# A change to a kernel

A Trainium2 kernel in raw Bass. Each change is traced through the code before it is run; then its result is given, and at the end why.

## The kernel

This version passes the check below.

~~~python
from contextlib import ExitStack
import numpy as np
import concourse.bass as bass
from concourse import mybir
F32 = mybir.dt.float32
F32R = mybir.dt.float32r
I32 = mybir.dt.int32
ALU = mybir.AluOpType
ACT = mybir.ActivationFunctionType
TABLES = 26
FEATURES = TABLES + 1
SLOTS = 32
COLUMNS = 14
PAIR_PARTS = 4
HOT = (1, 7, 13, 16, 19, 21, 23, 25)
GATHERED = tuple(i for i in range(TABLES) if i not in HOT)
GATHERS = len(GATHERED) // 2
GROUPS = tuple(range(min(4, GATHERS - n)) for n in range(0, GATHERS, 4))
EARLY = (2, 4)
FEATURE_OF = (0, *(1 + i for i in HOT), *(1 + i for i in GATHERED))
def pair_places():
    for k in range(4):
        for g in range(SLOTS):
            for i in range(PAIR_PARTS):
                c = 4 * i + k
                if g >= FEATURES or c >= COLUMNS:
                    yield 32 * k + g, i, None, False
                elif c + 1 <= g <= c + 13:
                    yield 32 * k + g, i, (c, g), False
                elif c + 14 < FEATURES and g != c + 14:
                    yield 32 * k + g, i, (min(g, c + 14), max(g, c + 14)), True
                else:
                    yield 32 * k + g, i, None, False
def dlrm_program(nc, ids, table_starts, gathered_tables, hot_ids, hot_tables, dense, w_dense, w_pairs, w2, columns,
                 late_rows, y):
    batch, dim = dense.shape
    P = 128
    tiles, units, unit = batch // P, 2, 64
    hidden1, hidden2 = w_pairs.shape[2], w2.shape[1]
    n1, n2 = hidden1 // P, hidden2 // P
    quads = 8
    halves = unit // 4 // quads
    n_hot = len(HOT)
    hot_rows = [next(r for r in range(P, 0, -1) if table.shape[0] % r == 0) for table in hot_tables]
    hot_parts = [table.shape[0] // r for table, r in zip(hot_tables, hot_rows)]
    max_parts = max(hot_parts)
    n_groups = len(GROUPS)
    ring = 6
    hot_list = [(n, c) for n in range(n_hot) for c in range(hot_parts[n])]
    act_share = [i for i, (n, c) in enumerate(hot_list) if c % 4 == 3]
    assert halves == 2 and n_groups == 3 and hidden1 == 512 and 1 + n_hot + 2 * GATHERS == FEATURES
    with ExitStack() as ctx:
        def sbuf(name, shape, dt=F32):
            return ctx.enter_context(nc.sbuf_tensor(name, shape, dt))
        def psum(name, shape):
            return ctx.enter_context(nc.psum_tensor(name, shape, F32))
        def sem(name):
            return ctx.enter_context(nc.semaphore(name))
        ids_sb = sbuf("ids_sb", [P, tiles * units, GATHERS], I32)
        starts_sb = sbuf("starts_sb", [P, GATHERS], I32)
        row_at = sbuf("row_at", [P, tiles * units, GATHERS], I32)
        rows = sbuf("rows", [P, tiles * units, GATHERS, dim])
        dense_rows = sbuf("dense_rows", [P, tiles, dim])
        whole_t = sbuf("whole_t", [P, 1 + n_hot, batch])
        features_t = sbuf("features_t", [P, P, SLOTS])
        pairs = sbuf("pairs", [P, 2, PAIR_PARTS, P])
        late_sb = sbuf("late_sb", [P, PAIR_PARTS], I32)
        w_pairs_sb = sbuf("w_pairs_sb", [P, PAIR_PARTS, hidden1])
        w_dense_sb = sbuf("w_dense_sb", [P, 2, hidden1])
        w_dense_sum = sbuf("w_dense_sum", [P, hidden1])
        w2_sb = sbuf("w2_sb", [P, n1, hidden2])
        columns_sb = sbuf("columns_sb", [P, n1 + n2 + n2])
        b1_sb, b2_sb, w3_sb = columns_sb[:, 0:n1], columns_sb[:, n1:n1 + n2], columns_sb[:, n1 + n2:n1 + 2 * n2]
        hidden1_t = sbuf("hidden1_t", [P, n1, P])
        hidden2_t = sbuf("hidden2_t", [P, n2, P])
        y_row = sbuf("y_row", [1, batch])
        ident = sbuf("ident", [P, P])
        row_ids = sbuf("row_ids", [P, n_hot, max_parts])
        hot_ids_sb = sbuf("hot_ids_sb", [P, n_hot, batch], I32)
        table_sb = sbuf("table_sb", [P, n_hot, max_parts * dim])
        table_hi = sbuf("table_hi", [P, 3, max_parts * dim], F32R)
        table_lo = sbuf("table_lo", [P, 3, max_parts * dim], F32R)
        distance = sbuf("distance", [P, batch])
        one_hot = sbuf("one_hot", [P, ring, batch], F32R)
        turn_ps = psum("turn_ps", [P, 3, 512])
        gram_ps = psum("gram_ps", [P, 2, quads, P])
        dense_ps = psum("dense_ps", [P, 512])
        ids_in, dense_in, rows_found = sem("ids_in"), sem("dense_in"), sem("rows_found")
        hot_in = [sem(f"hot_in{n}") for n in range(n_hot)]
        weights_in = sem("weights_in")
        w_dense_summed, start_zeroed = sem("w_dense_summed"), sem("start_zeroed")
        ident_zeroed, ident_made, row_ids_made = sem("ident_zeroed"), sem("ident_made"), sem("row_ids_made")
        hi_made, lo_made, distance_made = sem("hi_made"), sem("lo_made"), sem("distance_made")
        one_hot_dve, one_hot_act = sem("one_hot_dve"), sem("one_hot_act")
        one_hot_used, whole_made, dense_turned = sem("one_hot_used"), sem("whole_made"), sem("dense_turned")
        rows_in = [[sem(f"rows_in{at}_{n}") for n in range(n_groups)] for at in range(tiles * units)]
        turned = [[sem(f"turned{u}{n}") for n in range(n_groups)] for u in range(units)]
        placed_act, placed_dve, whole_placed = sem("placed_act"), sem("placed_dve"), sem("whole_placed")
        last_placed = sem("last_placed")
        gram_done, pairs_plain, pairs_whole = sem("gram_done"), sem("pairs_plain"), sem("pairs_whole")
        layer1_done, layer1_out = sem("layer1_done"), sem("layer1_out")
        layer2_done, layer2_out = sem("layer2_done"), sem("layer2_out")
        layer3_done, y_out, y_stored = sem("layer3_done"), sem("y_out"), sem("y_stored")
        n_weight_loads = 5
        act_groups, dve_groups = range(0, n_groups, 2), range(1, n_groups, 2)
        slots = features_t[:, :, :].rearrange("p b s -> p s b")
        flat_features = features_t[:, :, :].rearrange("p b s -> p (b s)")
        quad_rows = 3 * SLOTS + FEATURES
        def wait_placed(engine, t, u, n):
            if n in act_groups:
                engine.wait_ge(placed_act, (t * units + u) * len(act_groups) + n // 2 + 1)
            else:
                engine.wait_ge(placed_dve, (t * units + u) * len(dve_groups) + n // 2 + 1)
        def place(copy, u, n):
            slot = 1 + n_hot + 8 * n
            count = 2 * len(GROUPS[n])
            src = turn_ps[:, n, 0:count * unit].rearrange("p (s b) -> p s b", b=unit)
            return copy(slots[:, slot:slot + count, u * unit:(u + 1) * unit], src)
        def pair_block(t, u, half, j, k, first, count):
            at = FEATURES * j + first + k
            src = gram_ps[32 * j:32 * j + FEATURES, half, :, at:at + 4 * (count - 1) + 1:4].rearrange("p q i -> p i q")
            b = u * unit + half * quads * 4 + j
            return pairs[32 * k:32 * k + FEATURES, t % 2, 0:count, b:b + 4 * (quads - 1) + 1:4], src
        def hot_bank(n):
            return gram_ps[:, n % 2, 0:4, :].rearrange("p q c -> p (q c)")
        layer1_at = [dense_ps[:, m * P:(m + 1) * P] for m in range(n1)]
        layer2_at = [dense_ps[:, m * P:(m + 1) * P] for m in range(n2)]
        layer3_at = dense_ps[0:1, n2 * P:(n2 + 1) * P]
        last_layer1_at = [*(turn_ps[:, g, 0:P] for g in range(n_groups)), gram_ps[:, 0, 0, :]]
        last_layer2_at = [gram_ps[:, 0, 4, :], gram_ps[:, 1, 0, :]]
        last_layer3_at = gram_ps[0:1, 1, 4, :]
        y_line = y.rearrange("(o b) c -> o (b c)", o=1)
        with nc.Block() as block:
            @block.sync
            def _(sp):
                sp.dma_start(ids_sb[:, :, :], ids).then_inc(ids_in, 16)
                sp.dma_start(starts_sb[:, :], table_starts).then_inc(ids_in, 16)
                for n, table in enumerate(hot_tables):
                    sp.dma_start(hot_ids_sb[:, n, :], hot_ids[n:n + 1, :].broadcast_to([P, batch])).then_inc(hot_in[n], 16)
                    if n > 0:
                        sp.dma_start(table_sb[0:hot_rows[n], n, 0:hot_parts[n] * dim],
                                     table.rearrange("(p c) d -> p (c d)", c=hot_parts[n])).then_inc(hot_in[n], 16)
                sp.dma_start(late_sb[:, :], late_rows).then_inc(weights_in, 16)
                sp.dma_start(w_dense_sb[:, :, :], w_dense.rearrange("c p n -> p c n")).then_inc(weights_in, 16)
                sp.dma_start(w_pairs_sb[:, :, :], w_pairs).then_inc(weights_in, 16)
                sp.dma_start(w2_sb[:, :, :], w2.rearrange("(c p) n -> p c n", p=P)).then_inc(weights_in, 16)
                with sp.Fori(0, tiles) as t:
                    sp.wait_ge(y_out, t + 1)
                    sp.dma_start(y_line[:, bass.ds(t * P, P)], y_row[0:1, bass.ds(t * P, P)]).then_inc(y_stored, 16)
                sp.wait_ge(y_stored, 16 * tiles)
            @block.gpsimd
            def _(pool):
                nc.gpsimd.memset(ident[:, :], 0.0).then_inc(ident_zeroed, 1)
                for n in range(n_hot):
                    nc.gpsimd.iota(row_ids[:, n, 0:hot_parts[n]], pattern=[[1, hot_parts[n]]], base=0,
                                   channel_multiplier=hot_parts[n], allow_small_or_imprecise_dtypes=True).then_inc(row_ids_made, 1)
                pool.wait_ge(ident_zeroed, 1)
                nc.gpsimd.affine_select(out=ident[:, :], in_=ident[:, :], compare_op=ALU.not_equal, fill=1.0,
                                        base=0, pattern=[[-1, P]], channel_multiplier=1).then_inc(ident_made, 1)
                pool.wait_ge(rows_found, 1)
                for t in range(tiles):
                    for u in range(units):
                        for n, group in enumerate(GROUPS):
                            for m in group:
                                at = t * units + u
                                pool.indirect_dma_start(rows[:, at, 4 * n + m, :], None, gathered_tables,
                                                        bass.IndirectOffsetOnAxis(ap=row_at[:, at, 4 * n + m:4 * n + m + 1], axis=0)
                                                        ).then_inc(rows_in[at][n], 16)
            @block.scalar
            def _(act):
                act.dma_start(table_sb[0:hot_rows[0], 0, 0:hot_parts[0] * dim],
                              hot_tables[0].rearrange("(p c) d -> p (c d)", c=hot_parts[0])).then_inc(hot_in[0], 16)
                act.dma_start(dense_rows[:, :, :], dense.rearrange("(t p) d -> p t d", p=P)).then_inc(dense_in, 16)
                act.dma_start(columns_sb[:, :], columns).then_inc(weights_in, 16)
                def place_groups(t, u):
                    if t >= 1:
                        act.wait_ge(gram_done, ((t - 1) * units + u + 1) * halves)
                    for n in act_groups:
                        act.wait_ge(turned[u][n], t + 1)
                        place(act.copy, u, n).then_inc(placed_act, 1)
                def one_hot_part(i):
                    n, c = hot_list[i]
                    r = hot_rows[n]
                    if i >= ring:
                        act.wait_ge(one_hot_used, i - ring + 1)
                    if act_share.index(i) >= 1:
                        act.wait_ge(one_hot_act, act_share.index(i))
                    nc.scalar.activation(distance[0:r, :], hot_ids_sb[0:r, n, :], ACT.Abs, scale=-1.0,
                                         bias=row_ids[0:r, n, c:c + 1]).then_inc(distance_made, 1)
                    act.wait_ge(distance_made, act_share.index(i) + 1)
                    nc.scalar.activation(one_hot[0:r, i % ring, :], distance[0:r, :], ACT.Relu, scale=-1.0,
                                         bias=1.0).then_inc(one_hot_act, 1)
                def high_part(n):
                    act.wait_ge(hot_in[n], 32)
                    if n >= 3:
                        act.wait_ge(one_hot_used, sum(hot_parts[:n - 2]))
                    r, c = hot_rows[n], hot_parts[n] * dim
                    nc.scalar.activation(table_hi[0:r, n % 3, 0:c], table_sb[0:r, n, 0:c], ACT.Copy).then_inc(hi_made, 1)
                def copy_whole(n):
                    act.wait_ge(one_hot_used, sum(hot_parts[:n + 1]))
                    if n == n_hot - 1:
                        act.copy(features_t[:, :, n_hot], hot_bank(n)[:, 0:P]).then_inc(last_placed, 1)
                    nc.scalar.activation(whole_t[:, n + 1, :], hot_bank(n), ACT.Copy).then_inc(whole_made, 1)
                high_part(0)
                act.wait_ge(dense_turned, 1)
                nc.scalar.activation(whole_t[:, 0, :], turn_ps[:, 0, :], ACT.Copy).then_inc(whole_made, 1)
                high_part(1)
                act.wait_ge(row_ids_made, n_hot)
                for n in range(n_hot):
                    share = [i for i in act_share if hot_list[i][0] == n]
                    one_hot_part(share[0])
                    if n >= 1:
                        copy_whole(n - 1)
                    if n + 2 < n_hot:
                        high_part(n + 2)
                    for i in share[1:]:
                        one_hot_part(i)
                    if n - 1 in EARLY:
                        act.wait_ge(start_zeroed, 1)
                        place_groups(0, EARLY.index(n - 1))
                copy_whole(n_hot - 1)
                act.wait_ge(weights_in, 16 * n_weight_loads)
                def plain_pairs(t, u, half):
                    act.wait_ge(gram_done, (t * units + u) * halves + half + 1)
                    for j in range(4):
                        for k in range(4):
                            last = act.copy(*pair_block(t, u, half, j, k, 0, len(range(k, COLUMNS, 4))))
                        last.then_inc(pairs_plain, 1)
                def layer1_relu(t, at):
                    for m in range(n1):
                        if t < tiles - 1:
                            act.wait_ge(layer1_done, (t + 1) * n1)
                        else:
                            act.wait_ge(layer1_done, t * n1 + m + 1)
                        nc.scalar.activation(hidden1_t[:, m, :], at[m], ACT.Relu, bias=b1_sb[:, m:m + 1]).then_inc(layer1_out, 1)
                def layer2_relu(t, at):
                    act.wait_ge(layer2_done, t + 1)
                    for m in range(n2):
                        nc.scalar.activation(hidden2_t[:, m, :], at[m], ACT.Relu, bias=b2_sb[:, m:m + 1]).then_inc(layer2_out, 1)
                def results(t, at):
                    act.wait_ge(layer3_done, t + 1)
                    nc.scalar.activation(y_row[0:1, t * P:(t + 1) * P], at, ACT.Copy).then_inc(y_out, 1)
                for t in range(tiles):
                    plain_pairs(t, 0, 0)
                    if t >= 2:
                        results(t - 2, layer3_at)
                    if t >= 1:
                        place_groups(t, 1)
                    plain_pairs(t, 0, 1)
                    if t >= 1:
                        layer1_relu(t - 1, layer1_at)
                    plain_pairs(t, 1, 0)
                    if t + 1 < tiles:
                        place_groups(t + 1, 0)
                    plain_pairs(t, 1, 1)
                    if t >= 1:
                        layer2_relu(t - 1, layer2_at)
                layer1_relu(tiles - 1, last_layer1_at)
                results(tiles - 2, layer3_at)
                layer2_relu(tiles - 1, last_layer2_at)
                results(tiles - 1, last_layer3_at)
            @block.vector
            def _(dve):
                nc.vector.memset(features_t[:, :, FEATURES:SLOTS], 0.0).then_inc(start_zeroed, 1)
                nc.vector.memset(pairs[:, :, :, :], 0.0).then_inc(start_zeroed, 1)
                dve.wait_ge(ids_in, 32)
                starts = starts_sb[:, :].rearrange("p (o g) -> p o g", o=1).broadcast_to([P, tiles * units, GATHERS])
                nc.vector.tensor_tensor(row_at[:, :, :], ids_sb[:, :, :], starts, ALU.add).then_inc(rows_found, 1)
                dve.wait_ge(row_ids_made, n_hot)
                def place_whole(t, u):
                    dve.wait_ge(gram_done, ((t - 1) * units + u + 1) * halves)
                    b = t * P + u * unit
                    nc.vector.tensor_copy(slots[:, 0:1 + n_hot, u * unit:(u + 1) * unit],
                                          whole_t[:, :, b:b + unit]).then_inc(whole_placed, 1)
                def place_groups(t, u):
                    if t >= 1:
                        dve.wait_ge(gram_done, ((t - 1) * units + u + 1) * halves)
                    for n in dve_groups:
                        dve.wait_ge(turned[u][n], t + 1)
                        place(nc.vector.tensor_copy, u, n).then_inc(placed_dve, 1)
                def low_part(n):
                    r, c = hot_rows[n], hot_parts[n] * dim
                    dve.wait_ge(hi_made, n + 1)
                    nc.vector.tensor_tensor(table_lo[0:r, n % 3, 0:c], table_sb[0:r, n, 0:c],
                                            table_hi[0:r, n % 3, 0:c].bitcast(F32), ALU.subtract).then_inc(lo_made, 1)
                low_part(0)
                for i, (n, c) in enumerate(hot_list):
                    r = hot_rows[n]
                    if c == 0:
                        dve.wait_ge(hot_in[n], 32)
                    if i not in act_share:
                        if i >= ring:
                            dve.wait_ge(one_hot_used, i - ring + 1)
                        nc.vector.tensor_scalar(one_hot[0:r, i % ring, :], hot_ids_sb[0:r, n, :], row_ids[0:r, n, c:c + 1],
                                                None, ALU.is_equal).then_inc(one_hot_dve, 1)
                    if c == 1 and n + 1 < n_hot:
                        low_part(n + 1)
                    if c == 4 and n - 1 in EARLY:
                        dve.wait_ge(start_zeroed, 1)
                        place_groups(0, EARLY.index(n - 1))
                dve.wait_ge(weights_in, 16 * n_weight_loads)
                nc.vector.tensor_tensor(w_dense_sum[:, :], w_dense_sb[:, 0, :], w_dense_sb[:, 1, :], ALU.add).then_inc(w_dense_summed, 1)
                dve.wait_ge(whole_made, n_hot)
                nc.vector.tensor_copy(slots[:, 0:n_hot, :], whole_t[:, 0:n_hot, 0:P]).then_inc(whole_placed, 1)
                dve.wait_ge(whole_made, 1 + n_hot)
                def late_pairs(t, u, half):
                    for j in range(4):
                        dve.wait_ge(pairs_plain, ((t * units + u) * halves + half) * 4 + j + 1)
                        for k in range(4):
                            count = len(range(k, FEATURES - COLUMNS, 4))
                            dst, src = pair_block(t, u, half, j, k, COLUMNS, count)
                            late = late_sb[32 * k:32 * k + FEATURES, 0:count].rearrange("p (i o) -> p i o", o=1)
                            last = nc.vector.copy_predicated(dst, late.broadcast_to([FEATURES, count, quads]), src)
                    last.then_inc(pairs_whole, 1)
                for t in range(tiles):
                    if t >= 1:
                        place_whole(t, 1)
                    late_pairs(t, 0, 0)
                    if t >= 1:
                        place_groups(t, 1)
                    late_pairs(t, 0, 1)
                    if t + 1 < tiles:
                        place_whole(t + 1, 0)
                    late_pairs(t, 1, 0)
                    if t + 1 < tiles:
                        place_groups(t + 1, 0)
                    late_pairs(t, 1, 1)
            @block.tensor
            def _(pe):
                def transpose_groups(t, u):
                    for n, group in enumerate(GROUPS):
                        pe.wait_ge(rows_in[t * units + u][n], 16 * len(group))
                        for m in group:
                            last = nc.tensor.transpose(turn_ps[:, n, m * P:(m + 1) * P], rows[:, t * units + u, 4 * n + m, :], ident[:, :])
                        last.then_inc(turned[u][n], 1)
                def products(t, u):
                    if t == 0:
                        pe.wait_ge(whole_placed, 1)
                        pe.wait_ge(last_placed, 1)
                    else:
                        pe.wait_ge(whole_placed, 1 + (t - 1) * units + u + 1)
                    for n in range(n_groups):
                        wait_placed(pe, t, u, n)
                    for half in range(halves):
                        if t + u > 0:
                            pe.wait_ge(pairs_whole, (t * units + u - 1) * halves + half + 1)
                        for q in range(quads):
                            b = u * unit + (half * quads + q) * 4
                            last = nc.tensor.matmul(gram_ps[0:quad_rows, half, q, 0:4 * FEATURES],
                                                    flat_features[:, b * SLOTS:b * SLOTS + quad_rows],
                                                    features_t[:, b:b + 4, 0:FEATURES], start=True, stop=True)
                        last.then_inc(gram_done, 1)
                def layer1_dense(t, m, at):
                    nc.tensor.matmul(at[m], w_dense_sum[:, m * P:(m + 1) * P], whole_t[:, 0, t * P:(t + 1) * P], start=True, stop=False)
                def layer1_pairs(t, m, at):
                    pe.wait_ge(pairs_whole, (t + 1) * units * halves)
                    for i in range(PAIR_PARTS):
                        last = nc.tensor.matmul(at[m], w_pairs_sb[:, i, m * P:(m + 1) * P], pairs[:, t % 2, i, :],
                                                start=False, stop=(i == PAIR_PARTS - 1))
                    last.then_inc(layer1_done, 1)
                def layer2(t, at):
                    pe.wait_ge(layer1_out, (t + 1) * n1)
                    for m in range(n2):
                        for i in range(n1):
                            last = nc.tensor.matmul(at[m], w2_sb[:, i, m * P:(m + 1) * P],
                                                    hidden1_t[:, i, :], start=(i == 0), stop=(i == n1 - 1))
                    last.then_inc(layer2_done, 1)
                def layer3(t, at):
                    pe.wait_ge(layer2_out, (t + 1) * n2)
                    for i in range(n2):
                        last = nc.tensor.matmul(at, w3_sb[:, i:i + 1], hidden2_t[:, i, :], start=(i == 0), stop=(i == n2 - 1))
                    last.then_inc(layer3_done, 1)
                pe.wait_ge(ident_made, 1)
                pe.wait_ge(dense_in, 16)
                for t in range(tiles):
                    last = nc.tensor.transpose(turn_ps[:, 0, t * P:(t + 1) * P], dense_rows[:, t, :], ident[:, :])
                last.then_inc(dense_turned, 1)
                for i, (n, c) in enumerate(hot_list):
                    r = hot_rows[n]
                    if c == 0:
                        pe.wait_ge(lo_made, n + 1)
                        if n >= 2:
                            pe.wait_ge(whole_made, n)
                    if i in act_share:
                        pe.wait_ge(one_hot_act, act_share.index(i) + 1)
                    else:
                        pe.wait_ge(one_hot_dve, i + 1 - len([a for a in act_share if a < i]))
                    nc.tensor.matmul(hot_bank(n), table_hi[0:r, n % 3, c * dim:(c + 1) * dim],
                                     one_hot[0:r, i % ring, :], start=(c == 0), stop=False)
                    nc.tensor.matmul(hot_bank(n), table_lo[0:r, n % 3, c * dim:(c + 1) * dim],
                                     one_hot[0:r, i % ring, :], start=False, stop=(c == hot_parts[n] - 1)).then_inc(one_hot_used, 1)
                    if c == hot_parts[n] - 1 and n in EARLY:
                        u = EARLY.index(n)
                        pe.wait_ge(whole_made, 1)
                        if u == 1:
                            for g in range(n_groups):
                                wait_placed(pe, 0, 0, g)
                        transpose_groups(0, u)
                pe.wait_ge(whole_made, 1 + n_hot)
                pe.wait_ge(w_dense_summed, 1)
                for t in range(tiles):
                    products(t, 0)
                    if t >= 2:
                        layer3(t - 2, layer3_at)
                    if t >= 1:
                        transpose_groups(t, 1)
                        if t >= 2:
                            pe.wait_ge(y_out, t - 1)
                        for m in range(n1):
                            layer1_dense(t - 1, m, layer1_at)
                            layer1_pairs(t - 1, m, layer1_at)
                    products(t, 1)
                    if t + 1 < tiles:
                        transpose_groups(t + 1, 0)
                    if t >= 1:
                        layer2(t - 1, layer2_at)
                pe.wait_ge(pairs_whole, tiles * units * halves - 1)
                for m in range(n1):
                    layer1_dense(tiles - 1, m, last_layer1_at)
                for m in range(n1):
                    layer1_pairs(tiles - 1, m, last_layer1_at)
                layer3(tiles - 2, layer3_at)
                for i in range(n1):
                    pe.wait_ge(layer1_out, (tiles - 1) * n1 + i + 1)
                    for m in range(n2):
                        last = nc.tensor.matmul(last_layer2_at[m], w2_sb[:, i, m * P:(m + 1) * P],
                                                hidden1_t[:, i, :], start=(i == 0), stop=(i == n1 - 1))
                last.then_inc(layer2_done, 1)
                layer3(tiles - 1, last_layer3_at)
def kernel(**inputs):
    import numpy as _np
    import concourse.bacc as _bacc
    from concourse import mybir as _mybir
    from concourse.bass_utils import run_bass_kernel_spmd as _run
    nc = _bacc.Bacc("TRN2", target_bir_lowering=False, num_devices=1)
    arrays = {}
    def give(name, a):
        a = _np.ascontiguousarray(a)
        arrays[f"in_{name}"] = a
        return nc.dram_tensor(f"in_{name}", a.shape, _mybir.dt.from_np(a.dtype), kind="ExternalInput").ap()
    w1 = _np.asarray(inputs["W_top1"])
    dim = inputs["r_dense_features"].shape[1]
    pair_row = {}
    for a in range(FEATURES):
        for b in range(a + 1, FEATURES):
            pair_row[a, b] = dim + len(pair_row)
    w_pairs = _np.zeros((128, PAIR_PARTS, w1.shape[1]), w1.dtype)
    late_rows = _np.zeros((128, PAIR_PARTS), _np.int32)
    for p, i, pair, late in pair_places():
        if pair is not None:
            w_pairs[p, i] = w1[pair_row[tuple(sorted(FEATURE_OF[s] for s in pair))]]
            late_rows[p, i] = late
    w_dense = _np.stack([w1[:dim], w1[dim + len(pair_row):]])
    columns = _np.concatenate([_np.asarray(inputs[n]).reshape(-1, 128).T for n in ("b_top1", "b_top2", "W_top3")], axis=1)
    tables = [_np.asarray(inputs[f"tbl_{i}"]) for i in range(TABLES)]
    ids = _np.asarray(inputs["ids"])
    gather_ids = ids[:, list(GATHERED)].reshape(-1, 64, GATHERS, 2).transpose(3, 1, 0, 2).reshape(128, -1, GATHERS)
    starts = _np.cumsum([0] + [tables[i].shape[0] for i in GATHERED])[:-1].astype(_np.int32)
    table_starts = _np.repeat(starts.reshape(GATHERS, 2).T, 64, axis=0)
    args = [
        give("ids", gather_ids),
        give("table_starts", table_starts),
        give("gathered_tables", _np.concatenate([tables[i] for i in GATHERED])),
        give("hot_ids", ids.T[list(HOT)]),
        [give(f"tbl_{i}", tables[i]) for i in HOT],
        give("dense", inputs["r_dense_features"]),
        give("w_dense", w_dense),
        give("w_pairs", w_pairs),
        give("w2", inputs["W_top2"]),
        give("columns", columns),
        give("late_rows", late_rows),
    ]
    y = nc.dram_tensor("y", (inputs["ids"].shape[0], 1), _mybir.dt.float32, kind="ExternalOutput").ap()
    dlrm_program(nc, *args, y)
    r = _run(nc, [arrays], core_ids=[0])
    return r.results[0]["y"]
~~~

## The check

Each version is built for the chip and then run in the instruction-level simulator with its race detector on. The run must end, and the outputs must be finite and agree with the reference within bounds. A version can fail by a data race, a semaphore race, a deadlock, NaN or inf, wrong values, a read of memory that it has not written, or a refusal by the build. The simulator fills memory that was never written with NaN and refuses most reads of bytes that still belong to an earlier tile.

## Change 1, to the kernel above

~~~diff
--- before.py
+++ after.py
@@ -12,11 +12,11 @@
 SLOTS = 32
 COLUMNS = 14
 PAIR_PARTS = 4
-HOT = (1, 7, 13, 16, 19, 21, 23, 25)
+HOT = (1, 7, 13, 16, 19, 21)
 GATHERED = tuple(i for i in range(TABLES) if i not in HOT)
 GATHERS = len(GATHERED) // 2
 GROUPS = tuple(range(min(4, GATHERS - n)) for n in range(0, GATHERS, 4))
-EARLY = (2, 4)
+EARLY = (1, 4)
 FEATURE_OF = (0, *(1 + i for i in HOT), *(1 + i for i in GATHERED))
 def pair_places():
     for k in range(4):
@@ -31,7 +31,7 @@
                     yield 32 * k + g, i, (min(g, c + 14), max(g, c + 14)), True
                 else:
                     yield 32 * k + g, i, None, False
-def dlrm_program(nc, ids, table_starts, gathered_tables, hot_ids, hot_tables, dense, w_dense, w_pairs, w2, columns,
+def dlrm_program(nc, ids, gathered_tables, hot_ids, hot_tables, dense, w_dense, w_pairs, w2, columns,
                  late_rows, y):
     batch, dim = dense.shape
     P = 128
@@ -45,7 +45,7 @@
     hot_parts = [table.shape[0] // r for table, r in zip(hot_tables, hot_rows)]
     max_parts = max(hot_parts)
     n_groups = len(GROUPS)
-    ring = 6
+    ring = 8
     hot_list = [(n, c) for n in range(n_hot) for c in range(hot_parts[n])]
     act_share = [i for i, (n, c) in enumerate(hot_list) if c % 4 == 3]
     assert halves == 2 and n_groups == 3 and hidden1 == 512 and 1 + n_hot + 2 * GATHERS == FEATURES
@@ -56,8 +56,7 @@
             return ctx.enter_context(nc.psum_tensor(name, shape, F32))
         def sem(name):
             return ctx.enter_context(nc.semaphore(name))
-        ids_sb = sbuf("ids_sb", [P, tiles * units, GATHERS], I32)
-        starts_sb = sbuf("starts_sb", [P, GATHERS], I32)
+        ids_sb = sbuf("ids_sb", [P, tiles * units + 1, GATHERS], I32)
         row_at = sbuf("row_at", [P, tiles * units, GATHERS], I32)
         rows = sbuf("rows", [P, tiles * units, GATHERS, dim])
         dense_rows = sbuf("dense_rows", [P, tiles, dim])
@@ -80,7 +79,7 @@
         table_sb = sbuf("table_sb", [P, n_hot, max_parts * dim])
         table_hi = sbuf("table_hi", [P, 3, max_parts * dim], F32R)
         table_lo = sbuf("table_lo", [P, 3, max_parts * dim], F32R)
-        distance = sbuf("distance", [P, batch])
+        distance = sbuf("distance", [P, 2, batch])
         one_hot = sbuf("one_hot", [P, ring, batch], F32R)
         turn_ps = psum("turn_ps", [P, 3, 512])
         gram_ps = psum("gram_ps", [P, 2, quads, P])
@@ -99,7 +98,7 @@
         last_placed = sem("last_placed")
         gram_done, pairs_plain, pairs_whole = sem("gram_done"), sem("pairs_plain"), sem("pairs_whole")
         layer1_done, layer1_out = sem("layer1_done"), sem("layer1_out")
-        layer2_done, layer2_out = sem("layer2_done"), sem("layer2_out")
+        layer2_done, layer2_out, layer2_out_dve = sem("layer2_done"), sem("layer2_out"), sem("layer2_out_dve")
         layer3_done, y_out, y_stored = sem("layer3_done"), sem("y_out"), sem("y_stored")
         n_weight_loads = 5
         act_groups, dve_groups = range(0, n_groups, 2), range(1, n_groups, 2)
@@ -111,6 +110,11 @@
                 engine.wait_ge(placed_act, (t * units + u) * len(act_groups) + n // 2 + 1)
             else:
                 engine.wait_ge(placed_dve, (t * units + u) * len(dve_groups) + n // 2 + 1)
+        def split_columns(n):
+            c = hot_parts[n] * dim
+            return [slice(0, c // 2), slice(c // 2, c)] if n == 0 else [slice(0, c)]
+        def pieces_made(n):
+            return sum(len(split_columns(before)) for before in range(n))
         def place(copy, u, n):
             slot = 1 + n_hot + 8 * n
             count = 2 * len(GROUPS[n])
@@ -134,7 +138,6 @@
             @block.sync
             def _(sp):
                 sp.dma_start(ids_sb[:, :, :], ids).then_inc(ids_in, 16)
-                sp.dma_start(starts_sb[:, :], table_starts).then_inc(ids_in, 16)
                 for n, table in enumerate(hot_tables):
                     sp.dma_start(hot_ids_sb[:, n, :], hot_ids[n:n + 1, :].broadcast_to([P, batch])).then_inc(hot_in[n], 16)
                     if n > 0:
@@ -144,10 +147,12 @@
                 sp.dma_start(w_dense_sb[:, :, :], w_dense.rearrange("c p n -> p c n")).then_inc(weights_in, 16)
                 sp.dma_start(w_pairs_sb[:, :, :], w_pairs).then_inc(weights_in, 16)
                 sp.dma_start(w2_sb[:, :, :], w2.rearrange("(c p) n -> p c n", p=P)).then_inc(weights_in, 16)
-                with sp.Fori(0, tiles) as t:
+                with sp.Fori(0, tiles - 2) as t:
                     sp.wait_ge(y_out, t + 1)
                     sp.dma_start(y_line[:, bass.ds(t * P, P)], y_row[0:1, bass.ds(t * P, P)]).then_inc(y_stored, 16)
-                sp.wait_ge(y_stored, 16 * tiles)
+                sp.wait_ge(y_out, tiles)
+                sp.dma_start(y_line[:, (tiles - 2) * P:], y_row[0:1, (tiles - 2) * P:]).then_inc(y_stored, 16)
+                sp.wait_ge(y_stored, 16 * (tiles - 1))
             @block.gpsimd
             def _(pool):
                 nc.gpsimd.memset(ident[:, :], 0.0).then_inc(ident_zeroed, 1)
@@ -181,21 +186,23 @@
                 def one_hot_part(i):
                     n, c = hot_list[i]
                     r = hot_rows[n]
+                    at = act_share.index(i)
+                    if at >= 2:
+                        act.wait_ge(one_hot_act, at - 1)
+                    nc.scalar.activation(distance[0:r, at % 2, :], hot_ids_sb[0:r, n, :], ACT.Abs, scale=-1.0,
+                                         bias=row_ids[0:r, n, c:c + 1]).then_inc(distance_made, 1)
                     if i >= ring:
                         act.wait_ge(one_hot_used, i - ring + 1)
-                    if act_share.index(i) >= 1:
-                        act.wait_ge(one_hot_act, act_share.index(i))
-                    nc.scalar.activation(distance[0:r, :], hot_ids_sb[0:r, n, :], ACT.Abs, scale=-1.0,
-                                         bias=row_ids[0:r, n, c:c + 1]).then_inc(distance_made, 1)
-                    act.wait_ge(distance_made, act_share.index(i) + 1)
-                    nc.scalar.activation(one_hot[0:r, i % ring, :], distance[0:r, :], ACT.Relu, scale=-1.0,
+                    act.wait_ge(distance_made, at + 1)
+                    nc.scalar.activation(one_hot[0:r, i % ring, :], distance[0:r, at % 2, :], ACT.Relu, scale=-1.0,
                                          bias=1.0).then_inc(one_hot_act, 1)
                 def high_part(n):
                     act.wait_ge(hot_in[n], 32)
                     if n >= 3:
                         act.wait_ge(one_hot_used, sum(hot_parts[:n - 2]))
-                    r, c = hot_rows[n], hot_parts[n] * dim
-                    nc.scalar.activation(table_hi[0:r, n % 3, 0:c], table_sb[0:r, n, 0:c], ACT.Copy).then_inc(hi_made, 1)
+                    r = hot_rows[n]
+                    for own in split_columns(n):
+                        nc.scalar.activation(table_hi[0:r, n % 3, own], table_sb[0:r, n, own], ACT.Copy).then_inc(hi_made, 1)
                 def copy_whole(n):
                     act.wait_ge(one_hot_used, sum(hot_parts[:n + 1]))
                     if n == n_hot - 1:
@@ -233,9 +240,9 @@
                         else:
                             act.wait_ge(layer1_done, t * n1 + m + 1)
                         nc.scalar.activation(hidden1_t[:, m, :], at[m], ACT.Relu, bias=b1_sb[:, m:m + 1]).then_inc(layer1_out, 1)
-                def layer2_relu(t, at):
+                def layer2_relu(t, at, parts=range(n2)):
                     act.wait_ge(layer2_done, t + 1)
-                    for m in range(n2):
+                    for m in parts:
                         nc.scalar.activation(hidden2_t[:, m, :], at[m], ACT.Relu, bias=b2_sb[:, m:m + 1]).then_inc(layer2_out, 1)
                 def results(t, at):
                     act.wait_ge(layer3_done, t + 1)
@@ -244,28 +251,29 @@
                     plain_pairs(t, 0, 0)
                     if t >= 2:
                         results(t - 2, layer3_at)
+                    plain_pairs(t, 0, 1)
+                    if t == 0:
+                        place_groups(1, 0)
                     if t >= 1:
                         place_groups(t, 1)
-                    plain_pairs(t, 0, 1)
-                    if t >= 1:
                         layer1_relu(t - 1, layer1_at)
                     plain_pairs(t, 1, 0)
-                    if t + 1 < tiles:
+                    if 1 <= t < tiles - 1:
                         place_groups(t + 1, 0)
                     plain_pairs(t, 1, 1)
                     if t >= 1:
                         layer2_relu(t - 1, layer2_at)
                 layer1_relu(tiles - 1, last_layer1_at)
+                layer2_relu(tiles - 1, last_layer2_at, range(n2 - 1))
                 results(tiles - 2, layer3_at)
-                layer2_relu(tiles - 1, last_layer2_at)
                 results(tiles - 1, last_layer3_at)
             @block.vector
             def _(dve):
                 nc.vector.memset(features_t[:, :, FEATURES:SLOTS], 0.0).then_inc(start_zeroed, 1)
                 nc.vector.memset(pairs[:, :, :, :], 0.0).then_inc(start_zeroed, 1)
-                dve.wait_ge(ids_in, 32)
-                starts = starts_sb[:, :].rearrange("p (o g) -> p o g", o=1).broadcast_to([P, tiles * units, GATHERS])
-                nc.vector.tensor_tensor(row_at[:, :, :], ids_sb[:, :, :], starts, ALU.add).then_inc(rows_found, 1)
+                dve.wait_ge(ids_in, 16)
+                starts = ids_sb[:, tiles * units:, :].broadcast_to([P, tiles * units, GATHERS])
+                nc.vector.tensor_tensor(row_at[:, :, :], ids_sb[:, 0:tiles * units, :], starts, ALU.add).then_inc(rows_found, 1)
                 dve.wait_ge(row_ids_made, n_hot)
                 def place_whole(t, u):
                     dve.wait_ge(gram_done, ((t - 1) * units + u + 1) * halves)
@@ -279,10 +287,11 @@
                         dve.wait_ge(turned[u][n], t + 1)
                         place(nc.vector.tensor_copy, u, n).then_inc(placed_dve, 1)
                 def low_part(n):
-                    r, c = hot_rows[n], hot_parts[n] * dim
-                    dve.wait_ge(hi_made, n + 1)
-                    nc.vector.tensor_tensor(table_lo[0:r, n % 3, 0:c], table_sb[0:r, n, 0:c],
-                                            table_hi[0:r, n % 3, 0:c].bitcast(F32), ALU.subtract).then_inc(lo_made, 1)
+                    r = hot_rows[n]
+                    for piece, own in enumerate(split_columns(n)):
+                        dve.wait_ge(hi_made, pieces_made(n) + piece + 1)
+                        nc.vector.tensor_tensor(table_lo[0:r, n % 3, own], table_sb[0:r, n, own],
+                                                table_hi[0:r, n % 3, own].bitcast(F32), ALU.subtract).then_inc(lo_made, 1)
                 low_part(0)
                 for i, (n, c) in enumerate(hot_list):
                     r = hot_rows[n]
@@ -316,40 +325,48 @@
                     if t >= 1:
                         place_whole(t, 1)
                     late_pairs(t, 0, 0)
+                    late_pairs(t, 0, 1)
                     if t >= 1:
                         place_groups(t, 1)
-                    late_pairs(t, 0, 1)
                     if t + 1 < tiles:
                         place_whole(t + 1, 0)
+                    if t == 0:
+                        place_groups(1, 0)
                     late_pairs(t, 1, 0)
-                    if t + 1 < tiles:
+                    if 1 <= t < tiles - 1:
                         place_groups(t + 1, 0)
                     late_pairs(t, 1, 1)
+                dve.wait_ge(layer2_done, tiles)
+                nc.vector.tensor_scalar(hidden2_t[:, n2 - 1, :], last_layer2_at[n2 - 1], b2_sb[:, n2 - 1:n2], 0.0,
+                                        ALU.add, ALU.max).then_inc(layer2_out_dve, 1)
             @block.tensor
             def _(pe):
-                def transpose_groups(t, u):
-                    for n, group in enumerate(GROUPS):
+                def transpose_groups(t, u, groups=range(n_groups)):
+                    for n in groups:
+                        group = GROUPS[n]
                         pe.wait_ge(rows_in[t * units + u][n], 16 * len(group))
                         for m in group:
                             last = nc.tensor.transpose(turn_ps[:, n, m * P:(m + 1) * P], rows[:, t * units + u, 4 * n + m, :], ident[:, :])
                         last.then_inc(turned[u][n], 1)
-                def products(t, u):
-                    if t == 0:
-                        pe.wait_ge(whole_placed, 1)
-                        pe.wait_ge(last_placed, 1)
+                def products(t, u, half):
+                    if half == 0:
+                        if t == 0:
+                            pe.wait_ge(whole_placed, 1)
+                            pe.wait_ge(last_placed, 1)
+                        else:
+                            pe.wait_ge(whole_placed, 1 + (t - 1) * units + u + 1)
+                        for n in range(n_groups):
+                            wait_placed(pe, t, u, n)
+                    if t + u > 0:
+                        pe.wait_ge(pairs_whole, (t * units + u - 1) * halves + half + 1)
                     else:
-                        pe.wait_ge(whole_placed, 1 + (t - 1) * units + u + 1)
-                    for n in range(n_groups):
-                        wait_placed(pe, t, u, n)
-                    for half in range(halves):
-                        if t + u > 0:
-                            pe.wait_ge(pairs_whole, (t * units + u - 1) * halves + half + 1)
-                        for q in range(quads):
-                            b = u * unit + (half * quads + q) * 4
-                            last = nc.tensor.matmul(gram_ps[0:quad_rows, half, q, 0:4 * FEATURES],
-                                                    flat_features[:, b * SLOTS:b * SLOTS + quad_rows],
-                                                    features_t[:, b:b + 4, 0:FEATURES], start=True, stop=True)
-                        last.then_inc(gram_done, 1)
+                        pe.wait_ge(whole_made, n_hot + half)
+                    for q in range(quads):
+                        b = u * unit + (half * quads + q) * 4
+                        last = nc.tensor.matmul(gram_ps[0:quad_rows, half, q, 0:4 * FEATURES],
+                                                flat_features[:, b * SLOTS:b * SLOTS + quad_rows],
+                                                features_t[:, b:b + 4, 0:FEATURES], start=True, stop=True)
+                    last.then_inc(gram_done, 1)
                 def layer1_dense(t, m, at):
                     nc.tensor.matmul(at[m], w_dense_sum[:, m * P:(m + 1) * P], whole_t[:, 0, t * P:(t + 1) * P], start=True, stop=False)
                 def layer1_pairs(t, m, at):
@@ -365,8 +382,8 @@
                             last = nc.tensor.matmul(at[m], w2_sb[:, i, m * P:(m + 1) * P],
                                                     hidden1_t[:, i, :], start=(i == 0), stop=(i == n1 - 1))
                     last.then_inc(layer2_done, 1)
-                def layer3(t, at):
-                    pe.wait_ge(layer2_out, (t + 1) * n2)
+                def layer3(t, at, of_act=n2):
+                    pe.wait_ge(layer2_out, t * n2 + of_act)
                     for i in range(n2):
                         last = nc.tensor.matmul(at, w3_sb[:, i:i + 1], hidden2_t[:, i, :], start=(i == 0), stop=(i == n2 - 1))
                     last.then_inc(layer3_done, 1)
@@ -377,10 +394,10 @@
                 last.then_inc(dense_turned, 1)
                 for i, (n, c) in enumerate(hot_list):
                     r = hot_rows[n]
-                    if c == 0:
-                        pe.wait_ge(lo_made, n + 1)
-                        if n >= 2:
-                            pe.wait_ge(whole_made, n)
+                    if c == 0 and n >= 2:
+                        pe.wait_ge(whole_made, n)
+                    if c in (0, hot_parts[0] // 2):
+                        pe.wait_ge(lo_made, pieces_made(n) + 1 if c == 0 else pieces_made(n + 1))
                     if i in act_share:
                         pe.wait_ge(one_hot_act, act_share.index(i) + 1)
                     else:
@@ -396,37 +413,50 @@
                             for g in range(n_groups):
                                 wait_placed(pe, 0, 0, g)
                         transpose_groups(0, u)
-                pe.wait_ge(whole_made, 1 + n_hot)
                 pe.wait_ge(w_dense_summed, 1)
+                rows_before = [None, (2,2,2), (2,2,2), (3,3,4)]
+                soon = range(n_groups)
                 for t in range(tiles):
-                    products(t, 0)
+                    products(t, 0, 0)
                     if t >= 2:
                         layer3(t - 2, layer3_at)
-                    if t >= 1:
-                        transpose_groups(t, 1)
+                    products(t, 0, 1)
+                    if t >= 1:
                         if t >= 2:
                             pe.wait_ge(y_out, t - 1)
                         for m in range(n1):
+                            for g in range(n_groups):
+                                if m == rows_before[t][g]:
+                                    transpose_groups(t, 1, [g])
                             layer1_dense(t - 1, m, layer1_at)
                             layer1_pairs(t - 1, m, layer1_at)
-                    products(t, 1)
-                    if t + 1 < tiles:
-                        transpose_groups(t + 1, 0)
+                        for g in range(n_groups):
+                            if rows_before[t][g] == n1:
+                                transpose_groups(t, 1, [g])
+                    else:
+                        transpose_groups(1, 0)
+                    products(t, 1, 0)
+                    products(t, 1, 1)
+                    if 1 <= t < tiles - 1:
+                        transpose_groups(t + 1, 0, soon if t == 1 else soon[:-1])
                     if t >= 1:
                         layer2(t - 1, layer2_at)
+                    if 1 <= t < tiles - 1:
+                        transpose_groups(t + 1, 0, () if t == 1 else soon[-1:])
                 pe.wait_ge(pairs_whole, tiles * units * halves - 1)
                 for m in range(n1):
                     layer1_dense(tiles - 1, m, last_layer1_at)
                 for m in range(n1):
                     layer1_pairs(tiles - 1, m, last_layer1_at)
-                layer3(tiles - 2, layer3_at)
                 for i in range(n1):
                     pe.wait_ge(layer1_out, (tiles - 1) * n1 + i + 1)
                     for m in range(n2):
                         last = nc.tensor.matmul(last_layer2_at[m], w2_sb[:, i, m * P:(m + 1) * P],
                                                 hidden1_t[:, i, :], start=(i == 0), stop=(i == n1 - 1))
                 last.then_inc(layer2_done, 1)
-                layer3(tiles - 1, last_layer3_at)
+                layer3(tiles - 2, layer3_at)
+                pe.wait_ge(layer2_out_dve, 1)
+                layer3(tiles - 1, last_layer3_at, of_act=n2 - 1)
 def kernel(**inputs):
     import numpy as _np
     import concourse.bacc as _bacc
@@ -458,8 +488,7 @@
     starts = _np.cumsum([0] + [tables[i].shape[0] for i in GATHERED])[:-1].astype(_np.int32)
     table_starts = _np.repeat(starts.reshape(GATHERS, 2).T, 64, axis=0)
     args = [
-        give("ids", gather_ids),
-        give("table_starts", table_starts),
+        give("ids", _np.concatenate([gather_ids, table_starts[:, None]], axis=1)),
         give("gathered_tables", _np.concatenate([tables[i] for i in GATHERED])),
         give("hot_ids", ids.T[list(HOT)]),
         [give(f"tbl_{i}", tables[i]) for i in HOT],
~~~

### Trace

1. The hunks, in order.
 - `HOT` loses 23 and 25, `EARLY` becomes (1, 4), and `table_starts` leaves the arguments.
 - `ring` goes from 6 to 8.
 - `ids_sb` gains one row for the starts; `starts_sb` goes.
 - `distance` gains two buffers.
 - `layer2_out_dve` is new; `split_columns` and `pieces_made` are new.
 - SP makes one ids DMA instead of two, and stores the last two output tiles together.
 - ACT: `one_hot_part` reorders its waits, `high_part` works in pieces, `layer2_relu` takes `parts`, and the main loop and tail are reordered.
 - DVE: the starts come from `ids_sb`, `low_part` works in pieces, the main loop is reordered, and a tail `tensor_scalar` writes `hidden2_t[:, n2 - 1, :]`.
 - PE: `products` is per half, transposes move, `layer3` takes `of_act`, and the tail is reordered.
 - Host: starts are appended to the ids.

2. Shapes. `GATHERED` has 20 entries, `GATHERS` = 10, groups are 4, 4, 2. The assert gives 1 + 6 + 20 = 27. `place` uses slots 7–14, 15–22, 23–26. Group 2 reads 4 × 64 = 256 columns, which two 128-column transposes write. `rows_before` has four entries and `last_layer1_at` four, so tiles = 4 and n1 = 4; n2 = 2 from `last_layer2_at`. SBUF: `rows` grows by 4 KiB per partition, the ring by 4 KiB and `distance` by 2 KiB (batch 512), while `whole_t` and `hot_ids_sb` each lose 4 KiB and `table_sb` shrinks. No growth remains.

3. Ids. The host array is [128, 8 + 1, 10], matching `ids_sb`. One DMA gives 16, and `dve.wait_ge(ids_in, 16)` meets it. `ids_sb[:, 8:, :]` is [128, 1, 10], broadcast over 8 rows. Both adder inputs start at partition 0. Closed.

4. Are the table pieces counted correctly? Table 0 has two pieces and the others one, so `pieces_made` is 0, 2, 3, … `low_part(0)` waits for 1 then 2, `low_part(1)` for 3. PE at n = 0, c = 0 waits for `lo_made` 1, and at `hot_parts[0] // 2` for 2; at n = 1 for 3. Chunks below half lie wholly in the first piece, odd part counts included. Closed.

5. Distance buffers. Share entry `at` writes buffer `at % 2`, last read by Relu `at - 2`, whose increment brings `one_hot_act` to `at - 1`: exactly the wait. Ring slot i % 8 was last used by i − 8, and `one_hot_used` ≥ i − 7 covers it. Closed.

6. Early groups. PE transposes (0, 0) after n = 1; ACT places them at n = 2 and DVE at n = 2, c = 4. (0, 1) comes after n = 4, placed at n = 5. The DVE branch needs at least five parts in those tables; table sizes are left out of the text.

7. Half-wise start. `products(0,0,0)` writes half 0, last read by `copy_whole(4)`, which makes `whole_made` 1 + 5 = 6 = `n_hot + 0`. Half 1 was read by `copy_whole(5)`, giving 7. Closed.

8. Does `transpose_groups(1, 0)`, now ahead of `products(0,1,...)`, overwrite turn_ps still holding (0, 1)? `wait_placed(0,1)` has not run yet. ACT places (0, 1) before `copy_whole(5)`, whose increment PE awaited as `whole_made` 7. DVE places it before its first `whole_placed`, which PE also awaited. The Trainium skill's PSUM page says ScalarE and VectorE queues are strict FIFO, and those increments sit on later instructions of the same engines. The order holds.

9. Main loop, t = 1. `products(1,0,0)` waits for `pairs_whole` 3, made by `late_pairs(0,1,0)`. Transposes of (1, 1) come at m = 2, after `wait_placed(1,0)`. At t = 2, ACT's `place_groups(3,0)` needs group 2, transposed after `layer2(1)`; that waits for `layer1_out` 8, which ACT made earlier in t = 2. At t = 3, the m = 3 transposes stand behind `y_out` ≥ 2, and ACT made `results(1)` before `place_groups(3,1)`. No cycle.

10. Output stores. Fori issues two, the final DMA a third: 48 = 16 × (4 − 1). The final one waits for `y_out` 4. Closed.

11. The PE tail: who still reads `hidden2_t` when it is rewritten? `hidden2_t` is a single buffer [P, n2, P]. In the loop `layer3(t - 2, ...)` reaches only tile 1, so tile 2 belongs to the tail. `layer2_relu(2)` at ACT t = 3 writes tile 2's values, bringing `layer2_out` to 6.

12. In the tail PE now does layer 2 of tile 3, then `last.then_inc(layer2_done, 1)`, raising it to 4, and only afterwards `layer3(tiles - 2, layer3_at)`, which reads `hidden2_t[:, 0, :]` and `[:, 1, :]` as tile 2. Its wait is `layer2_out` ≥ 2 × 2 + 2 = 6, already met.

13. Against it, ACT's `layer2_relu(tiles - 1, last_layer2_at, range(n2 - 1))` waits for `layer2_done` ≥ 4 and writes `hidden2_t[:, 0, :]`. ACT runs this before `results(tiles - 2, ...)`, so it has no wait on `layer3_done` 3 first. DVE likewise waits only for `layer2_done` 4 and writes `hidden2_t[:, 1, :]`.

14. Can anything else order that read before those writes? `layer2_done` 4 is attached to a matmul issued before `layer3(2)`, so it says nothing about it. Neither ACT nor DVE waits for `layer3_done` 3 before writing. Before the change `layer3(tiles - 2)` stood ahead of layer 2, and TensorE's program-order completion, stated on the same page, let `layer2_done` 4 cover it. That cover is gone, and the write-after-read is unordered on both halves.

15. The other tail pieces. `last_layer2_at[0]` is in gram half 0's second bank, `[1]` in half 1's first, `last_layer3_at` in half 1's second, and `layer3_at` in dense_ps, so readers and writers use separate banks. The DVE `tensor_scalar` takes one PSUM input, a pointer scalar and an immediate, which is legal. `layer3(3)` waits for `layer2_out` 7 and `layer2_out_dve` 1, both reachable.

16. Weighing: slots, counts and waits elsewhere close, and no cycle was found, so the run should reach the tail. There the unordered pair on `hidden2_t` exists on every schedule, PE's read against ACT's and DVE's writes. Wrong values in tile 2 are possible as a consequence, but the race detector should report the missing order first. The forecast is a data race.

Verdict before the run: it fails with a data race (chance of passing: 4 in 100).

### Result

The version failed with a data race.

~~~text
RaceCondition: Single-core race (core 0)
WRITE(hidden2_t) without proper synchronization with prior op READ(hidden2_t) which is PE instruction #426, but this WRITE is only synchronized with PE instructions through #424.
Prior Instruction I-1857 :  PE Matmult out=[dt.float32@dense_ps_set+256:[[512, 1], [1, 128]]] in=[dt.float32@hidden2_t_set+128:[[256, 128], [1, 128]], dt.float32@columns_sb_set+7:[[8, 128], [1, 1]]] start_tensor_calc=False stop_tensor_calc=True tile_size=(128, 32) tile_position=(0, 0)  update:S[layer3_done]++1
Current Instruction I-1254 : DVE TensorScalarPtr wait:S[layer2_done]>=4 out=[dt.float32@hidden2_t_set+128:[[256, 128], [1, 128]]] in=[dt.float32@gram_ps_set+1024:[[2048, 128], [1, 128]], dt.float32@columns_sb_set+5:[[8, 128], [1, 1]], 0] op0=AluOpType.add reverse0=False op1=AluOpType.max reverse1=False apply_transpose=False is_tensor_scalar_addr=False is_scalar_tensor_tensor=False is_tensor_tensor_scan=False negate_second_output=False  update:S[layer2_out_dve]++1
~~~

## Trying a fix

Steps 12 to 14 found this fault. PE #426 belongs to the prior read, `layer3(tiles - 2, layer3_at)` with i = 1; #424 is the synchronization bound of DVE I-1254, whose wait is `layer2_done` >= 4. ACT's write needs the same added `layer3_done` wait.

~~~diff
--- before.py
+++ after.py
@@ -265,4 +265,5 @@
                         layer2_relu(t - 1, layer2_at)
                 layer1_relu(tiles - 1, last_layer1_at)
+                act.wait_ge(layer3_done, tiles - 1)
                 layer2_relu(tiles - 1, last_layer2_at, range(n2 - 1))
                 results(tiles - 2, layer3_at)
@@ -338,4 +339,5 @@
                     late_pairs(t, 1, 1)
                 dve.wait_ge(layer2_done, tiles)
+                dve.wait_ge(layer3_done, tiles - 1)
                 nc.vector.tensor_scalar(hidden2_t[:, n2 - 1, :], last_layer2_at[n2 - 1], b2_sb[:, n2 - 1:n2], 0.0,
                                         ALU.add, ALU.max).then_inc(layer2_out_dve, 1)
~~~

`layer3_done` 3 comes from the last matmul of `layer3(2)`, so both writers of `hidden2_t` now follow both of its reads. That matmul needs only `layer2_out` 6, which ACT supplies before its new wait, so no cycle arises. The fourth increment follows the third on PE, so the count is sound. A later fault could remain only in the last layer 3 and the final store, whose counts close; a pass is likely. Chance of passing: 93 in 100.

The patched version passed the check.

The pass confirms that the added waits close the race and leave no deadlock; nothing ran on a chip. The patch cures the fault, giving up overlap of tile 2's layer 3 with the last layer-2 ReLUs. Neither hunk ran alone. "needs only `layer2_out` 6" is false: PE's preceding waits reach `layer1_out` 16, which ACT also supplies earlier. Not "only in the last layer 3 and the final store": ACT's last `results` copies also follow.

## Why change 1 failed

The deciding rule, from the code and the message, is that a wait covers only what precedes its increment. In the starting kernel `layer3(tiles - 2, ...)` stood before tile 3's layer 2; matmuls complete in program order (the Trainium skill's PSUM page), so the wait for that layer 2 covered the read. ACT's `results(tiles - 2, ...)`, which waits for `layer3_done` 3, also stood before its last layer-2 ReLUs there; the change took both covers away. The Trainium skill's architecture page calls unsynchronised access to the same memory a real hazard, so a chip could read overwritten values; not run.

The trace in hindsight. Steps 12 to 14 decided it, and they hold. Step 1 miscounts one item: `distance` gains one buffer, which makes two in all. The first run's message confirms the DVE half; the ACT half is not named in it, and no run tested that half alone.

Step 6 rested on table sizes that are not printed; the patched version keeps `EARLY` at (1, 4) and passed, which bears the step out for the checked inputs. Step 8 took strict FIFO on ACT and DVE as completion order; the patched version keeps the early `transpose_groups(1, 0)` and no race was reported there, which settles nothing about the chip.

To carry over. When a reader of a single buffer is moved behind the instruction whose increment releases the buffer's next writers, recheck each writer's waits: the wait on that increment no longer covers the read, and another must. Double the buffer by tile, or make each writer wait on an increment that is ordered after the read.
